# One-hot ready semaphores per pair of ring slots, and the second layer's transposed-weight evacuation on one engine with one semaphore

A Trainium2 kernel in raw Bass, reviewed for correctness before it was run.

## The reference

~~~python
import numpy as np
import jax
import jax.numpy as jnp
def _softmax(x, axis=-1):
    return jax.nn.softmax(x, axis=axis)
def _gelu(x):
    return jax.nn.gelu(x, approximate=True)
def _silu(x):
    return jax.nn.silu(x)
def _sigmoid(x):
    return jax.nn.sigmoid(x)
def _layernorm(x, axis=-1, eps=1e-05):
    m = jnp.mean(x, axis=axis, keepdims=True)
    v = jnp.var(x, axis=axis, keepdims=True)
    return (x - m) / jnp.sqrt(v + eps)
def _scatter_add(tgt, idx, src, axis=0):
    return tgt.at[idx].add(src)
def _segment_sum(src, seg, n):
    return jax.ops.segment_sum(src, seg, n)
kernel_name = 'mk_gnn_ffn_d1_gnn_r8_9b7e7c'
def setup_inputs(seed: int=0):
    np.random.seed(seed)
    _w = jnp.asarray
    def _rec_inputs():
        import jax
        import jax.numpy as jnp
        _gk = jax.random.key(seed)
        x = -0.0001126 + 1 * jax.random.normal(jax.random.fold_in(_gk, 1), (1250, 768), jnp.float32)
        _s = jax.random.randint(jax.random.fold_in(_gk, 2), (10000,), 0, 1250, jnp.int32)
        _d = jax.random.randint(jax.random.fold_in(_gk, 3), (10000,), 0, 1250, jnp.int32)
        _loop = jnp.arange(1250, dtype=jnp.int32)
        src = jnp.concatenate([_s, _d, _loop])
        dst = jnp.concatenate([_d, _s, _loop])
        _o = jnp.argsort(dst, stable=True)
        src = src[_o]
        dst = dst[_o]
        return (x, src, dst)
    x, src, dst = _rec_inputs()
    def _L0_gnn_setup():
        import jax, jax.numpy as jnp
        import numpy as np
        N_NODES = 1250
        NEG_SLOPE = 0.2
        EPS = 1e-16
        def gat_layer(x, W, att_src, att_dst, bias, src, dst, heads, out_ch, concat):
            n = x.shape[0]
            h = (x @ W.T).reshape(n, heads, out_ch)
            a_src = jnp.einsum('nhc,hc->nh', h, att_src)
            a_dst = jnp.einsum('nhc,hc->nh', h, att_dst)
            e = a_src[src] + a_dst[dst]
            e = jax.nn.leaky_relu(e, NEG_SLOPE)
            m = jax.ops.segment_max(e, dst, num_segments=n)
            ex = jnp.exp(e - m[dst])
            denom = jax.ops.segment_sum(ex, dst, num_segments=n)
            alpha = ex / (denom[dst] + EPS)
            msg = alpha[:, :, None] * h[src]
            out = jax.ops.segment_sum(msg, dst, num_segments=n)
            if concat:
                out = out.reshape(n, heads * out_ch)
            else:
                out = out.mean(axis=1)
            return out + bias
        key = jax.random.key(seed)
        ks = jax.random.split(key, 12)
        x = jax.random.normal(ks[0], (N_NODES, 768), dtype=jnp.float32)
        edge_index = jax.random.randint(ks[1], (2, 20000), 0, N_NODES, dtype=jnp.int64)
        s1 = 1.0 / np.sqrt(768.0)
        W1 = jax.random.normal(ks[2], (8 * 128, 768), dtype=jnp.float32) * s1
        att_src1 = jax.random.normal(ks[3], (8, 128), dtype=jnp.float32) * (1.0 / np.sqrt(128.0))
        att_dst1 = jax.random.normal(ks[4], (8, 128), dtype=jnp.float32) * (1.0 / np.sqrt(128.0))
        b1 = jnp.zeros((8 * 128,), dtype=jnp.float32)
        s2 = 1.0 / np.sqrt(1024.0)
        W2 = jax.random.normal(ks[5], (1 * 768, 1024), dtype=jnp.float32) * s2
        att_src2 = jax.random.normal(ks[6], (1, 768), dtype=jnp.float32) * (1.0 / np.sqrt(768.0))
        att_dst2 = jax.random.normal(ks[7], (1, 768), dtype=jnp.float32) * (1.0 / np.sqrt(768.0))
        b2 = jnp.zeros((768,), dtype=jnp.float32)
        return {'x': x, 'edge_index': edge_index, 'W1': W1, 'att_src1': att_src1, 'att_dst1': att_dst1, 'b1': b1, 'W2': W2, 'att_src2': att_src2, 'att_dst2': att_dst2, 'b2': b2}
    _L0_gnn_all = _L0_gnn_setup()
    _L0_gnn_in = {k: v for k, v in _L0_gnn_all.items() if k in ('W1', 'att_src1', 'att_dst1', 'b1', 'W2', 'att_src2', 'att_dst2', 'b2')}
    del _L0_gnn_all
    def _L0_ffn_setup():
        import jax, jax.numpy as jnp
        import numpy as np
        ATOM = {'vm': 0, 'im': 1, 'cm': 2, 'sc': 3, 'cc': 4}
        TASK_PAIRS = [('vm', 'sc'), ('vm', 'cc'), ('im', 'sc'), ('im', 'cc'), ('cm', 'sc'), ('cm', 'cc')]
        SRC_IDX = np.array([[ATOM[l], ATOM[r]] for l, r in TASK_PAIRS], dtype=np.int32)
        DST_IDX = np.array([[ATOM[r], ATOM[l]] for l, r in TASK_PAIRS], dtype=np.int32)
        NCLS = 6
        NATOMS = 5
        def _l2norm(x, eps=1e-12):
            return x / jnp.clip(jnp.linalg.norm(x, axis=-1, keepdims=True), eps)
        key = jax.random.key(seed)
        ks = jax.random.split(key, 12)
        B, NPATCH, D, H = (64, 197, 768, 384)
        std = 0.02
        x = jax.random.normal(ks[0], (B, NCLS + NPATCH, D), dtype=jnp.float32)
        fc1_w = jax.random.normal(ks[1], (H, D), dtype=jnp.float32) * std
        fc1_b = jnp.zeros((H,), jnp.float32)
        fc2_w = jax.random.normal(ks[2], (D, H), dtype=jnp.float32) * std
        fc2_b = jnp.zeros((D,), jnp.float32)
        gate_pair = jax.random.normal(ks[3], (NCLS, 2, D), dtype=jnp.float32) * std
        atom_in_w = jax.random.normal(ks[4], (NATOMS, H, D), dtype=jnp.float32) * std
        atom_in_b = jax.random.normal(ks[5], (NATOMS, H), dtype=jnp.float32) * std
        atom_out_w = jax.random.normal(ks[6], (NATOMS, D, H), dtype=jnp.float32) * std
        atom_out_b = jax.random.normal(ks[7], (NATOMS, D), dtype=jnp.float32) * std
        balance_bias = jnp.zeros((NCLS, 2), jnp.float32)
        return {'x': x, 'fc1_w': fc1_w, 'fc1_b': fc1_b, 'fc2_w': fc2_w, 'fc2_b': fc2_b, 'gate_pair': gate_pair, 'atom_in_w': atom_in_w, 'atom_in_b': atom_in_b, 'atom_out_w': atom_out_w, 'atom_out_b': atom_out_b, 'balance_bias': balance_bias}
    _L0_ffn_all = _L0_ffn_setup()
    _L0_ffn_in = {k: v for k, v in _L0_ffn_all.items() if k in ('fc1_w', 'fc1_b', 'fc2_w', 'fc2_b', 'gate_pair', 'atom_in_w', 'atom_in_b', 'atom_out_w', 'atom_out_b', 'balance_bias')}
    del _L0_ffn_all
    return {'x': x, 'src': src, 'dst': dst, 'L0_gnn_W1': _L0_gnn_in['W1'], 'L0_gnn_att_src1': _L0_gnn_in['att_src1'], 'L0_gnn_att_dst1': _L0_gnn_in['att_dst1'], 'L0_gnn_b1': _L0_gnn_in['b1'], 'L0_gnn_W2': _L0_gnn_in['W2'], 'L0_gnn_att_src2': _L0_gnn_in['att_src2'], 'L0_gnn_att_dst2': _L0_gnn_in['att_dst2'], 'L0_gnn_b2': _L0_gnn_in['b2'], 'L0_ffn_fc1_w': _L0_ffn_in['fc1_w'], 'L0_ffn_fc1_b': _L0_ffn_in['fc1_b'], 'L0_ffn_fc2_w': _L0_ffn_in['fc2_w'], 'L0_ffn_fc2_b': _L0_ffn_in['fc2_b'], 'L0_ffn_gate_pair': _L0_ffn_in['gate_pair'], 'L0_ffn_atom_in_w': _L0_ffn_in['atom_in_w'], 'L0_ffn_atom_in_b': _L0_ffn_in['atom_in_b'], 'L0_ffn_atom_out_w': _L0_ffn_in['atom_out_w'], 'L0_ffn_atom_out_b': _L0_ffn_in['atom_out_b'], 'L0_ffn_balance_bias': _L0_ffn_in['balance_bias']}
def reference(x, src, dst, L0_gnn_W1, L0_gnn_att_src1, L0_gnn_att_dst1, L0_gnn_b1, L0_gnn_W2, L0_gnn_att_src2, L0_gnn_att_dst2, L0_gnn_b2, L0_ffn_fc1_w, L0_ffn_fc1_b, L0_ffn_fc2_w, L0_ffn_fc2_b, L0_ffn_gate_pair, L0_ffn_atom_in_w, L0_ffn_atom_in_b, L0_ffn_atom_out_w, L0_ffn_atom_out_b, L0_ffn_balance_bias):
    import jax
    import jax.numpy as jnp
    def _L0_gnn_ref(x, edge_index, W1, att_src1, att_dst1, b1, W2, att_src2, att_dst2, b2):
        import jax, jax.numpy as jnp
        import numpy as np
        N_NODES = 1250
        NEG_SLOPE = 0.2
        EPS = 1e-16
        def gat_layer(x, W, att_src, att_dst, bias, src, dst, heads, out_ch, concat):
            n = x.shape[0]
            h = (x @ W.T).reshape(n, heads, out_ch)
            a_src = jnp.einsum('nhc,hc->nh', h, att_src)
            a_dst = jnp.einsum('nhc,hc->nh', h, att_dst)
            e = a_src[src] + a_dst[dst]
            e = jax.nn.leaky_relu(e, NEG_SLOPE)
            m = jax.ops.segment_max(e, dst, num_segments=n)
            ex = jnp.exp(e - m[dst])
            denom = jax.ops.segment_sum(ex, dst, num_segments=n)
            alpha = ex / (denom[dst] + EPS)
            msg = alpha[:, :, None] * h[src]
            out = jax.ops.segment_sum(msg, dst, num_segments=n)
            if concat:
                out = out.reshape(n, heads * out_ch)
            else:
                out = out.mean(axis=1)
            return out + bias
        src, dst = (edge_index[0], edge_index[1])
        h = gat_layer(x, W1, att_src1, att_dst1, b1, src, dst, heads=8, out_ch=128, concat=True)
        h = jax.nn.relu(h)
        out = gat_layer(h, W2, att_src2, att_dst2, b2, src, dst, heads=1, out_ch=768, concat=True)
        return out
    def _L0_ffn_ref(x, fc1_w, fc1_b, fc2_w, fc2_b, gate_pair, atom_in_w, atom_in_b, atom_out_w, atom_out_b, balance_bias):
        import jax, jax.numpy as jnp
        import numpy as np
        ATOM = {'vm': 0, 'im': 1, 'cm': 2, 'sc': 3, 'cc': 4}
        TASK_PAIRS = [('vm', 'sc'), ('vm', 'cc'), ('im', 'sc'), ('im', 'cc'), ('cm', 'sc'), ('cm', 'cc')]
        SRC_IDX = np.array([[ATOM[l], ATOM[r]] for l, r in TASK_PAIRS], dtype=np.int32)
        DST_IDX = np.array([[ATOM[r], ATOM[l]] for l, r in TASK_PAIRS], dtype=np.int32)
        NCLS = 6
        NATOMS = 5
        def _l2norm(x, eps=1e-12):
            return x / jnp.clip(jnp.linalg.norm(x, axis=-1, keepdims=True), eps)
        src = jnp.asarray(SRC_IDX)
        dst = jnp.asarray(DST_IDX)
        D = x.shape[-1]
        H = atom_in_w.shape[1]
        cls_tokens = x[:, :NCLS]
        patch_tokens = x[:, NCLS:]
        patch_out = jax.nn.gelu(patch_tokens @ fc1_w.T + fc1_b, approximate=False) @ fc2_w.T + fc2_b
        gate_in = _l2norm(cls_tokens.astype(jnp.float32))
        gate_w = _l2norm(gate_pair.astype(jnp.float32))
        gate_logits = jnp.einsum('bnd,nrd->bnr', gate_in, gate_w) + balance_bias[None]
        route_probs = jax.nn.softmax(gate_logits, axis=-1)
        chosen_route = jnp.argmax(route_probs, axis=-1)
        hid_all = jax.nn.gelu(jnp.einsum('bnd,ahd->bnah', cls_tokens, atom_in_w) + atom_in_b[None, None], approximate=False)
        sh_pair = hid_all[:, jnp.arange(NCLS)[:, None], src, :]
        route_out_w = atom_out_w[dst.reshape(-1)].reshape(NCLS, 2, D, H)
        route_candidates = jnp.einsum('bnrh,nrdh->bnrd', sh_pair, route_out_w) + atom_out_b[dst][None]
        chosen_w = jnp.take_along_axis(route_probs, chosen_route[..., None], axis=-1)
        chosen_cand = jnp.take_along_axis(route_candidates, chosen_route[:, :, None, None], axis=2)[:, :, 0]
        cls_out = chosen_cand * chosen_w.astype(chosen_cand.dtype)
        return jnp.concatenate([cls_out, patch_out], axis=1)
    edge_index = jnp.stack([src, dst])
    x = x + _L0_gnn_ref(_layernorm(x, axis=-1), edge_index, L0_gnn_W1, L0_gnn_att_src1, L0_gnn_att_dst1, L0_gnn_b1, L0_gnn_W2, L0_gnn_att_src2, L0_gnn_att_dst2, L0_gnn_b2)
    x = x + _L0_ffn_ref(_layernorm(x, axis=-1)[None], L0_ffn_fc1_w, L0_ffn_fc1_b, L0_ffn_fc2_w, L0_ffn_fc2_b, L0_ffn_gate_pair, L0_ffn_atom_in_w, L0_ffn_atom_in_b, L0_ffn_atom_out_w, L0_ffn_atom_out_b, L0_ffn_balance_bias)[0]
    return x
_drawn_inputs = setup_inputs
def setup_inputs(seed=0):
    import zlib
    import numpy as np
    out = dict(_drawn_inputs(seed))
    spreads = {'L0_gnn_b1': (0.0, 0.1),
     'L0_gnn_b2': (0.0, 0.1),
     'L0_ffn_fc1_b': (0.0, 0.334),
     'L0_ffn_fc2_b': (0.0, 0.1),
     'L0_ffn_balance_bias': (0.0, 0.8)}
    factors = {'L0_gnn_att_dst1': 5.077,
     'L0_gnn_att_src2': 7.814,
     'L0_gnn_att_dst2': 64.0,
     'L0_ffn_gate_pair': 64.0,
     'L0_ffn_atom_in_w': 8.0,
     'L0_ffn_atom_in_b': 30.805,
     'L0_ffn_atom_out_w': 8.0,
     'L0_ffn_atom_out_b': 64.0}
    for name, (base, spread) in spreads.items():
        noise = np.random.default_rng([zlib.crc32(name.encode()), seed]).standard_normal(out[name].shape)
        drawn = base * np.exp(spread * noise) if base else spread * noise
        out[name] = jnp.asarray(drawn.astype(out[name].dtype))
    for name, factor in factors.items():
        out[name] = (out[name] * factor).astype(out[name].dtype)
    return out
~~~

## The kernel before

This version passed the check below.

Parts that the change does not touch are left out, as marked.

~~~python
from contextlib import ExitStack
import concourse.bass as bass
from concourse import mybir
F32 = mybir.dt.float32
F32R = mybir.dt.float32r
F16 = mybir.dt.float16
I32 = mybir.dt.int32
ACT = mybir.ActivationFunctionType
ALU = mybir.AluOpType
RMAX = bass.bass_isa.ReduceOp.max
N, D = 1250, 768
H, C = 8, 128
HC = H * C
FH = 384
NE = 21250
NP = 125
NT = N // NP
NG = NT // 2
GW = 2 * NP
CE = 125
NCH = NE // CE
NS = NCH // 2
NQ = (NS + 1) // 2
CLOSE = 16
RING = 4
KD, KC, KF = D // 128, HC // 128, FH // 128
HALF = D // 2
NCLS, NATOM = 6, 5
SLOPE = 0.2
EPS = 1e-16
LN_EPS = 1e-5
NORM_EPS = 1e-12
FLOOR = -1e29
BANKS3 = [(0, 500), (500, 500), (1000, 250)]
TBANK = [0, 1, 6, 7, 0]
TFREE = [0, -3, -2, -1, 1]
ATOM_SRC = [(0, 3), (0, 4), (1, 3), (1, 4), (2, 3), (2, 4)]
def ds(start, size):
    return bass.ds(start, size)
def alone(engine):
# ... lines 41 to 51 left out
def gnn_ffn_kernel(nc, x, src_cols, dst_cols, dst_rows, W1, W1T, as1T, ad1T, b1c, W2, W2T, as2T, ad2T,
                   b2, fc1T, fc1b, fc2T, fc2b, gate_pair, atom_inT, atom_inb, atom_outT, atom_outb,
                   balance, out):
    h1_d = nc.dram_tensor("h1_scratch", (N, HC), F32).ap()
    row_d = nc.dram_tensor("src_logit_rows", (H, 2, N), F32).ap()
    lc_d = nc.dram_tensor("log_count_scratch", (N, N), F32).ap()
    ctx = ExitStack()
    with ctx:
        def sb(name, shape, dt=F32, where=ctx):
            return where.enter_context(nc.sbuf_tensor(name, shape, dt))
        def sem(name):
            return ctx.enter_context(nc.semaphore(name))
# ... lines 64 to 100 left out
        LC = sb("LC", [NP, NT, N])
# ... lines 102 to 144 left out
        PT = [sb(f"PT{s}", [NP, NT, GW], F32, p3) for s in range(2)]
# ... lines 146 to 149 left out
        L = [sb(f"L{r}", [NP, N], F32, p3) for r in range(4)]
# ... lines 151 to 207 left out
        p4.close()
        bank = [ctx.enter_context(nc.psum_tensor(f"bank{b}", [128, 512], F32)) for b in range(8)]
        consts_made = sem("consts_made")
        att_in, w1n_in, w1_in, w2n_in, w2_in = (sem(n) for n in ("att_in", "w1n_in", "w1_in", "w2n_in", "w2_in"))
        ffn_in, bias_in, edges_in = sem("ffn_in"), sem("bias_in"), sem("edges_in")
        attz_set = sem("attz_set")
        wattp, watt_done = sem("wattp"), sem("watt_done")
        x_in = [sem(f"x_in{p}") for p in range(2)]
        stat_step, rstd_ready, xn_ready, xt_full, xT_ready = (
            sem(n) for n in ("stat_step", "rstd_ready", "xn_ready", "xt_full", "xT_ready"))
        logit_full, logit_rows, column_full, logit_done, h1_full, h1_out = (
            sem(n) for n in ("logit_full", "logit_rows", "column_full", "logit_done", "h1_full", "h1_out"))
        h1_stored = [sem(f"h1_stored{p}") for p in range(2)]
        rows_stored = sem("rows_stored")
        span_step, span_max, spans_ready = sem("span_step"), sem("span_max"), sem("spans_ready")
        oh_ready = [sem(f"oh_ready{a}") for a in range(RING)]
        oh_used = [sem(f"oh_used{a}") for a in range(RING)]
        cnt_full, ln_done, lc_done, lc_stored = (sem(n) for n in ("cnt_full", "ln_done", "lc_done", "lc_stored"))
        head_in = [sem(f"head_in{q}") for q in range(2)]
        asb_in = [sem(f"asb_in{q}") for q in range(2)]
        nadh_done, stt_done, max_done, nm_ready = (sem(n) for n in ("nadh_done", "stt_done", "max_done", "nm_ready"))
        exp_done, tb_full, tb_evac, agg_done = (sem(n) for n in ("exp_done", "tb_full", "tb_evac", "agg_done"))
        dn_done, rden_ready, rdb_full, rdb_ready = (sem(n) for n in ("dn_done", "rden_ready", "rdb_full", "rdb_ready"))
        mul_done, relu_done = sem("mul_done"), sem("relu_done")
        tile_ready, h2_full, h2a_done, h2b_done = (sem(n) for n in ("tile_ready", "h2_full", "h2a_done", "h2b_done"))
        row_full, row_out = sem("row_full"), sem("row_out")
        lct_in = [sem(f"lct_in{j}") for j in range(2)]
        stt5, max5, nm5_ready, exp5 = sem("stt5"), sem("max5"), sem("nm5_ready"), sem("exp5")
        t5_full, t5_even, t5_odd = sem("t5_full"), sem("t5_even"), sem("t5_odd")
        y_full, y_evac = sem("y_full"), sem("y_evac")
        dn5_done, rden5_done, agg5 = sem("dn5_done"), sem("rden5_done"), sem("agg5")
        x5_in = [sem(f"x5_in{j}") for j in range(2)]
        xb_done = [sem(f"xb_done{j}") for j in range(2)]
        x2_done = [sem(f"x2_done{j}") for j in range(2)]
        ln_step, y_ready = sem("ln_step"), sem("y_ready")
        x2f_done = [sem(f"x2f_done{j}") for j in range(2)]
        hid_full, gelu_done, ffn_full = sem("hid_full"), sem("gelu_done"), sem("ffn_full")
        out_done = [sem(f"out_done{j}") for j in range(2)]
        out_stored = [sem(f"out_stored{j}") for j in range(2)]
        atom_in_sem = [sem(f"atom_in_sem{i}") for i in range(3)]
        atom_used, cls_in, hid_done = sem("atom_used"), sem("cls_in"), sem("hid_done")
        tokT_done, tok_saved, cand_read = sem("tokT_done"), sem("tok_saved"), sem("cand_read")
        pick_zero, pick_done, gate_step, cls_done, cls_stored = (
            sem(n) for n in ("pick_zero", "pick_done", "gate_step", "cls_done", "cls_stored"))
        gate_exp, gate_root = sem("gate_exp"), sem("gate_root")
# ... lines 253 to 257 left out
        def _(sp):
            def load_x(p, t):
                sp.dma_start(xin[p][:, :], x[ds(t * NP, NP), :]).then_inc(x_in[p], 16)
            def store_h1(p, i):
                sp.wait_ge(h1_out, 2 * i + (p + 1))
                sp.dma_start(h1_d[ds((2 * i + p) * NP, NP), :], h1st[p][:, :]).then_inc(h1_stored[p], 16)
            def store_lc(p, i):
                sp.wait_ge(lc_done, 2 * i + (p + 1))
                sp.dma_start(lc_d[ds((2 * i + p) * NP, NP), :], LC[:, ds(2 * i + p, 1), :]
                             .rearrange("p t n -> p (t n)")).then_inc(lc_stored, 16)
            sp.dma_start(dsr[:, :], dst_rows).then_inc(edges_in, 16)
# ... lines 269 to 372 left out
        def _(pool):
# ... lines 374 to 379 left out
            pool.iota(iota16[:, :], pattern=[[1, N]], base=0, channel_multiplier=0,
                      allow_small_or_imprecise_dtypes=True).then_inc(consts_made, 1)
            pool.iota(tlo[:, :], pattern=[[NP, NT]], base=0, channel_multiplier=0,
                      allow_small_or_imprecise_dtypes=True).then_inc(consts_made, 1)
            pool.iota(cidx[:, 0:1], pattern=[[0, 1]], base=NS, channel_multiplier=-1,
                      allow_small_or_imprecise_dtypes=True).then_inc(consts_made, 1)
            pool.iota(cidx[:, 1:2], pattern=[[0, 1]], base=1, channel_multiplier=1,
                      allow_small_or_imprecise_dtypes=True).then_inc(consts_made, 1)
            pool.memset(powers[:, 0:1], -0.5).then_inc(powers_set, 1)
            pool.memset(powers[:, 1:4], 0.5).then_inc(powers_set, 1)
# ... lines 390 to 433 left out
        def _(act):
# ... lines 435 to 495 left out
            def rdb_copy(hh, k, first=False, last=False):
# ... lines 497 to 503 left out
                i = (k - lag) % 2
                act.copy(rdb[i][:, :], bank[4 + i][:, 0:GW]).then_inc(rdb_ready, 1)
            def relu(hh, k, first=False, last=False):
                lag = 4
# ... lines 508 to 515 left out
                act.activation(hT[:, ds(h, 1), g * GW:(g + 1) * GW].rearrange("c h n -> c (h n)"),
                               tmp[(k - lag) % 2][:, :], ACT.Relu, bias=b1_sb[:, ds(h, 1)], scale=1.0
                               ).then_inc(relu_done, 1)
            def step(hh, k, **at_end):
                evac(hh, k, **at_end)
                rdb_copy(hh, k, **at_end)
                if not (at_end.get("first") and k == 0):
                    exp(hh, k, **at_end)
                relu(hh, k, **at_end)
# ... lines 525 to 527 left out
            for k in range(2 * NG):
                step(0, k, first=True)
            with act.Fori(1, H // 2) as hh:
                for k in range(2 * NG):
                    step(hh, k)
            step(H // 2 - 1, 2 * NG, last=True)
            act.wait_ge(w2_in, 16)
            act.wait_ge(watt_done, 5)
# ... lines 536 to 539 left out
            for k in range(2 * NG + 1, 2 * NG + 4):
                step(H // 2 - 1, k, last=True)
            act.wait_ge(max_done, NT * H)
            act.wait_ge(lc_stored, 16 * NT)
            act.wait_ge(relu_done, NG * H)
            act.wait_ge(agg_done, NG * H)
            def tile_of_hT(p, i):
                freed(act, h2_full, 2 * i + (p - 1))
                act.copy(h1Tt_hi[p][:, :, :], hT[:, :, ds((2 * i + p) * NP, NP)]).then_inc(tile_ready, 1)
            def h2_out(p, i):
                act.wait_ge(h2_full, 2 * i + (p + 1))
                act.copy(h2[:, ds(2 * i + p, 1), 0:HALF].rearrange("p t n -> p (t n)"),
                         bank[2 * p][0:NP, 0:HALF]).then_inc(h2a_done, 1)
            tile_of_hT(0, 0)
            tile_of_hT(1, 0)
            with act.Fori(0, NG - 1) as i:
                for p in range(2):
                    h2_out(p, i)
                    tile_of_hT(p, i + 1)
            def exp_5(i):
                act.wait_ge(nm5_ready, i + 1)
                for j in range(2):
                    e = act.activation(L5[j][:, :], L5[j][:, :], ACT.Exp, bias=nm5[:, j:j + 1], scale=1.0,
                                       accum_out=den5[:, j:j + 1])
                e.then_inc(exp5, 1)
            def evac_5(i, first=False):
                for b in range(0, 5, 2):
                    act.wait_ge(t5_full, 5 * i + b + 1)
                    if b == 0 and not first:
                        act.wait_ge(agg5, 2 * i)
                    act.copy(PT5[:, 2 * b:2 * b + 2, :],
                             bank[0][0:NP, 0:2 * GW].rearrange("p (s n) -> p s n", s=2)).then_inc(t5_even, 1)
            def ffn_5(i, tokens=False):
                for c in range(3):
                    act.wait_ge(y_full, 3 * i + c + 1)
                    act.copy(yT[:, 2 * c:2 * c + 2, :, :], bank[(c + 1) % 2][:, 0:2 * GW]
                             .rearrange("p (k j n) -> p k j n", k=2, j=2)).then_inc(y_evac, 1)
                if tokens:
                    act.wait_ge(y_evac, 3)
                    act.copy(tokT[:, :, :], yT[:, :, 0, 0:NCLS]).then_inc(tokT_done, 1)
                act.wait_ge(hid_full, i + 1)
                for m in range(KF):
                    g = act.activation(gT[:, m, :], bank[6 + m // 2][:, (m % 2) * GW:(m % 2 + 1) * GW], ACT.Gelu,
                                       bias=fc1b_sb[:, m:m + 1], scale=1.0)
                g.then_inc(gelu_done, 1)
            def hidden_of_atoms(group, atoms_from, atoms_to):
                for a in range(atoms_from, atoms_to):
# ... lines 587 to 592 left out
            for p in range(2):
                h2_out(p, NG - 1)
            evac_5(0, first=True)
            exp_5(1)
            evac_5(1)
            ffn_5(0, tokens=True)
            act.wait_ge(cls_in, 16 * 15)
            hidden_of_atoms(0, 0, 3)
# ... lines 601 to 610 left out
            evac_5(4)
            ffn_5(3)
            ffn_5(4)
        @block.tensor
        def _(pe):
            def add_chunks(a, first=False):
                for b, (c0, w) in enumerate(BANKS3):
                    mm = pe.matmul(bank[b][0:NP, 0:w], ohd[a][:, :], ohs[a][:, c0:c0 + w],
                                   start=first, stop=False, skip_group_check=True)
                mm.then_inc(oh_used[a], 1)
            def count_edges(p, i):
                count = pe.value_load(spans[0:1, ds(2 * i + (NT + p), 1)], min_val=2, max_val=NQ)
                before = pe.value_load(spans[0:1, ds(2 * i + (2 * NT + p), 1)], min_val=0, max_val=NQ * NT)
                freed(pe, ln_done, 2 * i + p)
                for a in range(RING):
                    pe.wait_ge(oh_ready[a], before + 1)
                    add_chunks(a, first=(a == 0))
                with pe.Fori(1, count) as c:
                    for a in range(RING):
                        pe.wait_ge(oh_ready[a], before + c + 1)
                        add_chunks(a)
                for b, (c0, w) in enumerate(BANKS3):
                    mm = pe.matmul(bank[b][0:NP, 0:CLOSE], zeros16[:, 0:NP], iota16[:, 0:CLOSE],
                                   start=False, stop=True, skip_group_check=True)
                mm.then_inc(cnt_full, 1)
            pe.wait_ge(consts_made, 5)
            pe.wait_ge(spans_ready, 1)
            count_edges(0, 0)
            count_edges(1, 0)
            pe.wait_ge(w1n_in, 16)
            pe.wait_ge(attz_set, 3)
            for b in range(2):
                for h in range(H):
                    mm = pe.matmul(bank[6 + b][0:2 * H, 0:HALF], attz[:, h, :], w1n_sb[:, h, b * HALF:(b + 1) * HALF],
                                   start=(h == 0), stop=(h == H - 1))
# ... lines 646 to 773 left out
            for k in range(2 * NG, 2 * NG + 2):
                step(H // 2 - 1, k, last=True)
            pe.wait_ge(mul_done, NG * H)
            pe.wait_ge(rdb_ready, NG * H)
            pe.wait_ge(tb_evac, NG * NG * H)
            def second_features(p, i):
# ... lines 780 to 782 left out
                for part, (rows, weights, split) in enumerate(((h1Tt_hi, w2_hi, w2_hi_done), (h1Tt_hi, w2_lo, w2_lo_done),
                                                               (h1Tt_lo, w2_hi, None))):
                    if part == 2:
                        pe.wait_ge(tile_lo_done, 2 * i + (p + 1))
                    for k in range(KC):
                        if part < 2 and p == 0 and isinstance(i, int) and i == 0:
                            pe.wait_ge(split, k + 1)
                        for b, (c0, w) in enumerate(((0, HALF), (HALF, HALF + 2))):
                            mm = pe.matmul(bank[2 * p + b][0:NP, 0:w], rows[p][:, k, :], weights[:, k, c0:c0 + w],
                                           start=(part == 0 and k == 0), stop=(part == 2 and k == KC - 1))
                mm.then_inc(h2_full, 1)
            def spread_logits(p, i):
                pe.wait_ge(h2b_done, 2 * i + (p + 1))
                freed(pe, row_out, 2 * i + (p - 1))
                pe.matmul(bank[4 + p][0:NP, 0:NP], as2c[p][:, 0:1].to_broadcast([NP, NP]), ident[0:NP, 0:NP],
                          start=True, stop=True).then_inc(row_full, 1)
            second_features(0, 0)
            second_features(1, 0)
# ... lines 801 to 804 left out
                second_features(1, i)
                spread_logits(0, i)
            spread_logits(1, NG - 2)
            for k in range(KC):
                mm = pe.matmul(bank[6][0:NP, 0:GW], watt2[:, k, 0:1].to_broadcast([128, NP]), hT[:, k, N - GW:N],
                               start=(k == 0), stop=(k == KC - 1))
            mm.then_inc(row_full, 1)
            second_features(0, NG - 1)
            second_features(1, NG - 1)
            pe.wait_ge(row_out, NT - 1)
            pe.wait_ge(h2a_done, NT)
            pe.wait_ge(h2b_done, NT)
            def turn_5(i):
                pe.wait_ge(exp5, i + 1)
                for b in range(5):
                    out, before = ((t5_even, 3 * i), (t5_odd, 2 * i))[b % 2]
                    if b >= 2:
                        pe.wait_ge(out, before + b // 2)
                    elif i > 0:
                        pe.wait_ge(out, before)
                        if i > 1:
                            pe.wait_ge(y_evac, 3 * (i - 1))
                    for s in range(2):
                        for j in range(2):
                            mm = pe.transpose(bank[b % 2][0:NP, (2 * s + j) * NP:(2 * s + j + 1) * NP],
                                              L5[j][:, (2 * b + s) * NP:(2 * b + s + 1) * NP], ident[0:NP, 0:NP])
                    mm.then_inc(t5_full, 1)
            def aggregate_5(i, j):
                if j == 0:
                    pe.wait_ge(t5_even, 3 * i + 3)
                    pe.wait_ge(t5_odd, 2 * i + 2)
                freed(pe, x2_done[j], i)
                for b in range(2):
                    for s in range(NT):
                        mm = pe.matmul(bank[2 + 2 * j + b][0:NP, 0:HALF], PT5[:, s, j * NP:(j + 1) * NP],
                                       h2[:, s, b * HALF:(b + 1) * HALF], start=(s == 0), stop=(s == NT - 1))
                mm.then_inc(agg5, 1)
            def turn_y(i):
                pe.wait_ge(y_ready, 2 * i + 2)
                for c in range(3):
                    if c < 2:
                        if i < NG - 1:
                            pe.wait_ge(*((t5_odd, 2 * i + 4), (t5_even, 3 * i + 6))[c])
                    else:
                        pe.wait_ge(y_evac, 3 * i + 1)
                    for kk in range(2):
                        for j in range(2):
                            k = 2 * c + kk
                            mm = pe.transpose(bank[(c + 1) % 2][:, (2 * kk + j) * NP:(2 * kk + j + 1) * NP],
                                              y5[j][:, k * 128:(k + 1) * 128], ident[0:NP, 0:NP])
                    mm.then_inc(y_full, 1)
            def ffn_up(i, atoms=range(0)):
                pe.wait_ge(y_evac, 3 * i + 3)
                freed(pe, out_done[1], i)
                for a in atoms:
                    pe.wait_ge(tokT_done, 1)
                    pe.wait_ge(atom_in_sem[a % 3], 16 * (a // 3 + 1))
                    w = atom_w[a % 3][:, :].rearrange("p (k n) -> p k n", k=KD)
# ... lines 863 to 868 left out
                for m in range(KF):
                    for k in range(KD):
                        mm = pe.matmul(bank[6 + m // 2][:, (m % 2) * GW:(m % 2 + 1) * GW],
                                       fc1_sb[:, k, m * 128:(m + 1) * 128],
                                       yT[:, k, :, :].rearrange("p j n -> p (j n)"),
# ... lines 874 to 924 left out
        def _(dve):
# ... lines 926 to 930 left out
            dve.wait_ge(consts_made, 8)
            dve.tensor_scalar(a1[:, :], tlo[:, :], cmax[:, 0:1], None, ALU.is_le).then_inc(span_step, 1)
            dve.tensor_scalar(a2[:, :], tlo[:, :], float(NP - 1), cmin[:, 0:1], ALU.add, ALU.is_ge
                              ).then_inc(span_step, 1)
            dve.wait_ge(span_step, 4)
            dve.tensor_tensor(a3[:, :], a1[:, :], a2[:, :], ALU.mult).then_inc(span_step, 1)
            dve.wait_ge(span_step, 5)
            dve.tensor_scalar(vv[:, 0:NT], a3[:, :], cidx[:, 0:1], None, ALU.mult).then_inc(span_step, 1)
            dve.tensor_scalar(vv[:, NT:2 * NT], a3[:, :], cidx[:, 1:2], None, ALU.mult).then_inc(span_step, 1)
            dve.memset(srcf[:, NCH:NCH + 6], -1.0)
            dve.memset(dstf[:, NCH:NCH + 6], -1.0)
            dve.tensor_copy(srcf[:, 0:NCH], srci[:, :])
            dve.tensor_copy(dstf[:, 0:NCH], dsti[:, :]).then_inc(span_step, 1)
            for a in range(RING):
                dve.memset(ohd[a][:, :], 0.0).then_inc(oh_used[a], 1)
            dve.wait_ge(span_max, 1)
            dve.tensor_scalar(sp0[:, 0:NT], vr[0:1, 0:NT], -1.0, float(NS), ALU.mult, ALU.add).then_inc(span_step, 1)
            dve.wait_ge(span_step, 9)
            dve.tensor_scalar(sp0[:, 0:NT], sp0[:, 0:NT], float(NS - 1), None, ALU.min).then_inc(span_step, 1)
            dve.wait_ge(span_step, 10)
            dve.tensor_tensor(hi0[:, :], vr[0:1, NT:2 * NT], sp0[:, 0:NT], ALU.subtract).then_inc(span_step, 1)
            dve.wait_ge(span_step, 11)
            dve.tensor_scalar(hi0[:, :], hi0[:, :], 1.0, 0.5, ALU.max, ALU.mult).then_inc(span_step, 1)
            dve.wait_ge(span_step, 12)
            dve.tensor_scalar(hi0[:, :], hi0[:, :], 0.25, None, ALU.add).then_inc(span_step, 1)
            dve.wait_ge(span_step, 13)
            dve.tensor_scalar(hi0[:, :], hi0[:, :], 2.0 ** 23, None, ALU.add).then_inc(span_step, 1)
            dve.wait_ge(span_step, 14)
            dve.tensor_scalar(sp0[:, NT:2 * NT], hi0[:, :], -2.0 ** 23, 2.0, ALU.add, ALU.max).then_inc(span_step, 1)
            dve.memset(sp0[:, 2 * NT:2 * NT + 1], 0.0).then_inc(span_step, 1)
            for t in range(1, NT):
                dve.wait_ge(span_step, 15 + t)
                dve.tensor_tensor(sp0[:, 2 * NT + t:2 * NT + t + 1], sp0[:, 2 * NT + t - 1:2 * NT + t],
                                  sp0[:, NT + t - 1:NT + t], ALU.add).then_inc(span_step, 1)
            dve.wait_ge(span_step, 15 + NT)
            dve.tensor_copy(spans[:, :], sp0[:, :]).then_inc(spans_ready, 1)
            def one_hots(p, i):
                start = dve.value_load(spans[0:1, ds(2 * i + p, 1)], min_val=0, max_val=NS - 1)
                count = dve.value_load(spans[0:1, ds(2 * i + (NT + p), 1)], min_val=2, max_val=NQ)
                before = dve.value_load(spans[0:1, ds(2 * i + (2 * NT + p), 1)], min_val=0, max_val=NQ * NT)
                with dve.Fori(0, count) as c:
                    pair = (start + 2 * c).with_bounds(min_val=0, max_val=NS + 1)
                    for a in range(RING):
                        dve.wait_ge(oh_used[a], before + c + 1)
                        dve.tensor_scalar(ohs[a][:, :], iota16[:, :], srcf[:, ds(2 * pair + a, 1)], None,
                                          ALU.is_equal)
                        dve.tensor_scalar(ohd[a][:, :], iota16[:, ds((2 * i + p) * NP, NP)],
                                          dstf[:, ds(2 * pair + a, 1)], None, ALU.is_equal
                                          ).then_inc(oh_ready[a], 1)
            def mend(p, i):
                dve.wait_ge(ln_done, 2 * i + (p + 1))
                v = LC[:, ds(2 * i + p, 1), :].rearrange("p t n -> p (t n)")
                dve.scalar_tensor_tensor(v, v, 1e30, v, ALU.mult, ALU.min).then_inc(lc_done, 1)
            def statistics(p, i):
                t = 2 * i + p
                dve.wait_ge(x_in[p], 16 * (i + 1))
                for b in range(2):
                    s = dve.bn_stats(stats[p][:, b, :], xin[p][:, b * HALF:(b + 1) * HALF])
                s.then_inc(stat_step, 1)
                dve.wait_ge(stat_step, 3 * t + 1)
                alone(dve)
                dve.bn_aggr(mv[p][:, :], stats[p][:, :, :]).then_inc(stat_step, 1)
                dve.wait_ge(stat_step, 3 * t + 2)
                dve.tensor_scalar(var[p][:, :], mv[p][:, 1:2], LN_EPS, None, ALU.add).then_inc(stat_step, 1)
            def normalise(p, i):
                t = 2 * i + p
# ... lines 997 to 1000 left out
            def logits_out(p, i):
                t = 2 * i + p
                dve.wait_ge(logit_full, t + 1)
                dve.tensor_copy(tile_rows[p][:, :], bank[5][0:2 * H, 0:NP])
                dve.tensor_copy(rows1[:, 0, ds(t * NP, NP)], bank[5][0:H, 0:NP])
                dve.tensor_scalar(rows1[:, 1, ds(t * NP, NP)], bank[5][0:H, 0:NP], SLOPE, None, ALU.mult
                                  ).then_inc(logit_rows, 1)
                dve.tensor_tensor(xT_lo[p][:, :, :], xT[p][:, :, :], xT_hi[p][:, :, :].bitcast(F32), ALU.subtract
                                  ).then_inc(xT_lo_done, 1)
            def logit_columns_out(p, i):
                t = 2 * i + p
                dve.wait_ge(column_full, t + 1)
                dve.tensor_scalar(nad1[:, :, ds(t, 1)].rearrange("p h t -> p (h t)"),
                                  bank[5][0:NP, 128 + H:128 + 2 * H], SLOPE - 1.0, None, ALU.mult
                                  ).then_inc(logit_done, 1)
            dve.wait_ge(spans_ready, 1)
# ... lines 1017 to 1097 left out
            def multiply(hh, k, first=False, last=False):
# ... lines 1099 to 1106 left out
                i = (k - lag) % 2
                dve.tensor_tensor(tmp[i][:, :], bank[2 + i][:, 0:GW], rdb[i][:, :], ALU.mult).then_inc(mul_done, 1)
            def step(hh, k, **at_end):
                logits(hh, k, **at_end)
# ... lines 1111 to 1136 left out
            def row_of(source, t, start, width):
                dve.wait_ge(row_full, t + 1)
                dve.tensor_copy(asb2[:, 0, ds(start, width)], source[0:NP, 0:width])
                dve.tensor_scalar(asb2[:, 1, ds(start, width)], source[0:NP, 0:width], SLOPE, None, ALU.mult
                                  ).then_inc(row_out, 1)
            def tile_row(p, i):
                row_of(bank[4 + p], 2 * i + p, (2 * i + p) * NP, NP)
            def tile_lower(p, i):
                dve.wait_ge(tile_ready, 2 * i + (p + 1))
                dve.tensor_tensor(h1Tt_lo[p][:, :, :], hT[:, :, ds((2 * i + p) * NP, NP)],
                                  h1Tt_hi[p][:, :, :].bitcast(F32), ALU.subtract).then_inc(tile_lo_done, 1)
            tile_lower(0, 0)
# ... lines 1149 to 1161 left out
            tile_row(1, NG - 2)
            row_of(bank[6], NT - 2, N - GW, GW)
            def reciprocals_5(i):
                dve.wait_ge(exp5, i + 1)
                dve.tensor_scalar(dn5[:, :], den5[:, :], EPS, None, ALU.add).then_inc(dn5_done, 1)
                dve.wait_ge(dn5_done, i + 1)
                dve.reciprocal(rden5[:, :], dn5[:, :]).then_inc(rden5_done, 1)
            def logits_5(i, first=False):
                for j in range(2):
                    if not first:
                        dve.wait_ge(t5_full, 5 * i)
                        alone(dve)
                    dve.scalar_tensor_tensor(L5[j][:, :], asb2[:, 1, :], nad2[:, 2 * i + j:2 * i + j + 1],
                                             asb2[:, 0, :], ALU.add, ALU.max).then_inc(stt5, 1)
                for j in range(2):
                    dve.wait_ge(stt5, 2 * i + (j + 1))
                    dve.wait_ge(lct_in[j], 16 * (i + 1))
                    alone(dve)
                    dve.tensor_tensor_reduce(out=L5[j][:, :], in0=L5[j][:, :], in1=LCt[j][:, :], scale=1.0,
                                             scalar=-3e38, op0=ALU.add, op1=ALU.max,
                                             accum_out=mx5[:, j:j + 1]).then_inc(max5, 1)
                dve.wait_ge(max5, 2 * i + 2)
                dve.tensor_scalar(nm5[:, :], mx5[:, :], FLOOR, -1.0, ALU.max, ALU.mult).then_inc(nm5_ready, 1)
            def weights_out(i):
                for b in (1, 3):
                    dve.wait_ge(t5_full, 5 * i + b + 1)
                    if b == 1 and i > 0:
                        dve.wait_ge(agg5, 2 * i)
                    dve.tensor_copy(PT5[:, 2 * b:2 * b + 2, :],
                                    bank[1][0:NP, 0:2 * GW].rearrange("p (s n) -> p s n", s=2)).then_inc(t5_odd, 1)
            def norm_5(i, j, first=False):
                n = 3 * (2 * i + j)
                dve.wait_ge(agg5, 2 * i + (j + 1))
                dve.wait_ge(xb_done[j], i + 1)
                dve.wait_ge(rden5_done, i + 1)
                if not first:
                    dve.wait_ge(x2f_done[j], i)
                for b in range(2):
                    c = slice(b * HALF, (b + 1) * HALF)
                    s = dve.scalar_tensor_tensor(x2[j][:, c], bank[2 + 2 * j + b][0:NP, 0:HALF], rden5[:, j:j + 1],
                                                 x5[j][:, c], ALU.mult, ALU.add)
                s.then_inc(x2_done[j], 1)
                dve.wait_ge(x2_done[j], i + 1)
                for b in range(2):
                    s = dve.bn_stats(stats5[j][:, b, :], x2[j][:, b * HALF:(b + 1) * HALF])
# ... lines 1207 to 1210 left out
                dve.wait_ge(ln_step, n + 2)
                dve.tensor_scalar(var5[j][:, :], mv5[j][:, 1:2], LN_EPS, None, ALU.add).then_inc(ln_step, 1)
                dve.wait_ge(rstd5_ready, 2 * i + (j + 1))
                if not first:
                    dve.wait_ge(y_full, 3 * i)
                dve.tensor_scalar(y5[j][:, :], x2[j][:, :], mv5[j][:, 0:1], rstd5[j][:, 0:1],
                                  ALU.subtract, ALU.mult).then_inc(y_ready, 1)
# ... lines 1218 to 1227 left out
            def link(ins):
                steps[0] += 1
                ins.then_inc(gate_step, 1)
                dve.wait_ge(gate_step, steps[0])
            def save_tokens():
                dve.wait_ge(y_ready, 1)
                dve.tensor_copy(tok_y[:, :], y5[0][0:NCLS, :])
                dve.tensor_copy(tok_x[:, :], x2[0][0:NCLS, :]).then_inc(tok_saved, 1)
            def gate_logits():
# ... lines 1237 to 1244 left out
                dve.wait_ge(gate_root, 1)
                link(dve.tensor_scalar(nr[:, :], sr[:, :], NORM_EPS, None, ALU.max))
                link(dve.tensor_scalar(lg[0][:, :], nr[:, 1:3], nr[:, 0:1], None, ALU.mult))
                link(dve.reciprocal(lg[1][:, :], lg[0][:, :]))
                link(dve.tensor_tensor(lg[2][:, :], dots[:, :], lg[1][:, :], ALU.mult))
                link(dve.tensor_tensor(lg[0][:, :], lg[2][:, :], bal[:, :], ALU.add))
                link(dve.tensor_reduce(g1[0][:, :], lg[0][:, :], mybir.AxisListType.X, ALU.max))
                link(dve.tensor_scalar(lg[1][:, :], lg[0][:, :], g1[0][:, 0:1], None, ALU.subtract))
            def gate_weights():
                dve.wait_ge(gate_exp, 1)
                link(dve.tensor_reduce(g1[1][:, :], lg[2][:, :], mybir.AxisListType.X, ALU.add))
                link(dve.reciprocal(g1[2][:, :], g1[1][:, :]))
                link(dve.tensor_scalar(lg[3][:, :], lg[2][:, :], g1[2][:, 0:1], None, ALU.mult))
                link(dve.tensor_tensor(g1[3][:, :], lg[3][:, 1:2], lg[3][:, 0:1], ALU.is_gt))
                link(dve.tensor_scalar(g1[4][:, :], g1[3][:, :], -1.0, 1.0, ALU.mult, ALU.add))
# ... lines 1260 to 1266 left out
                        dve.tensor_copy(pick[:, a_to, :, n], hid[:, a_from * KF:(a_from + 1) * KF, n]
                                        ).then_inc(pick_done, 1)
            def add_route(r, used, weight):
                dve.wait_ge(atom_used, used)
                for b in range(2):
                    c = slice(b * HALF, (b + 1) * HALF)
                    s = dve.tensor_tensor(cw[:, r, c], bank[6 + b][0:NCLS, 0:HALF], bo[:, r, c], ALU.add)
                s.then_inc(cand_read, 1)
                dve.wait_ge(cand_read, 2 - r)
                return dve.scalar_tensor_tensor(tok_x[:, :], cw[:, r, :], weight[:, 0:1], tok_x[:, :],
                                                ALU.mult, ALU.add)
            dve.wait_ge(row_out, NT - 1)
            logits_5(0, first=True)
            for p in range(2):
                h2_out(p, NG - 1)
            weights_out(0)
            reciprocals_5(0)
            logits_5(1)
            norm_5(0, 0, first=True)
            save_tokens()
            weights_out(1)
            norm_5(0, 1, first=True)
            reciprocals_5(1)
            logits_5(2)
            gate_logits()
            for j in range(2):
                norm_5(1, j)
                out_5(0, j, first=True)
            weights_out(2)
            reciprocals_5(2)
            logits_5(3)
            for j in range(2):
                norm_5(2, j)
                out_5(1, j)
            weights_out(3)
            pick_hidden()
            gate_weights()
            reciprocals_5(3)
            logits_5(4)
            for j in range(2):
                norm_5(3, j)
                out_5(2, j)
            weights_out(4)
            link(add_route(1, NATOM + 3, g1[5]))
            reciprocals_5(4)
            for j in range(2):
                norm_5(4, j)
                out_5(3, j)
            add_route(0, NATOM + 5, g1[0]).then_inc(cls_done, 1)
            for j in range(2):
                out_5(4, j)
def kernel(**inputs):
    import numpy as np
    import concourse.bacc as bacc
    from concourse.bass_utils import run_bass_kernel_spmd
    a = {k: np.asarray(v) for k, v in inputs.items()}
    W1, W2 = a["L0_gnn_W1"], a["L0_gnn_W2"]
    fed = {
# ... lines 1325 to 1351 left out
    for name, value in fed.items():
        value = np.ascontiguousarray(value)
        arrays[f"in_{name}"] = value
        args.append(nc.dram_tensor(f"in_{name}", value.shape, mybir.dt.from_np(value.dtype), kind="ExternalInput").ap())
    out = nc.dram_tensor("out_0", (N, D), F32, kind="ExternalOutput").ap()
# ... lines 1357 to 1360 left out
~~~

## The change

The edge-counting phase signals finished one-hot tiles once per pair of ring slots instead of once per slot, so the Vector engine issues fewer increments and the Tensor engine takes fewer waits. In the second attention layer, the Scalar engine now copies all five transposed weight blocks of a node group from PSUM into `PT5`. Previously the Vector engine took the two odd blocks. A single counter, `t5_evac`, replaces `t5_even` and `t5_odd`, and the Vector engine's program loses `weights_out`.

~~~diff
--- before.py
+++ after.py
@@ -219,9 +219,9 @@
             sem(n) for n in ("logit_full", "logit_rows", "column_full", "logit_done", "h1_full", "h1_out"))
         h1_stored = [sem(f"h1_stored{p}") for p in range(2)]
         rows_stored = sem("rows_stored")
         span_step, span_max, spans_ready = sem("span_step"), sem("span_max"), sem("spans_ready")
-        oh_ready = [sem(f"oh_ready{a}") for a in range(RING)]
+        oh_ready = [sem(f"oh_ready{pair}") for pair in range(RING // 2)]
         oh_used = [sem(f"oh_used{a}") for a in range(RING)]
         cnt_full, ln_done, lc_done, lc_stored = (sem(n) for n in ("cnt_full", "ln_done", "lc_done", "lc_stored"))
         head_in = [sem(f"head_in{q}") for q in range(2)]
         asb_in = [sem(f"asb_in{q}") for q in range(2)]
@@ -232,10 +232,9 @@
         tile_ready, h2_full, h2a_done, h2b_done = (sem(n) for n in ("tile_ready", "h2_full", "h2a_done", "h2b_done"))
         row_full, row_out = sem("row_full"), sem("row_out")
         lct_in = [sem(f"lct_in{j}") for j in range(2)]
         stt5, max5, nm5_ready, exp5 = sem("stt5"), sem("max5"), sem("nm5_ready"), sem("exp5")
-        t5_full, t5_even, t5_odd = sem("t5_full"), sem("t5_even"), sem("t5_odd")
-        y_full, y_evac = sem("y_full"), sem("y_evac")
+        t5_full, t5_evac, y_full, y_evac = sem("t5_full"), sem("t5_evac"), sem("y_full"), sem("y_evac")
         dn5_done, rden5_done, agg5 = sem("dn5_done"), sem("rden5_done"), sem("agg5")
         x5_in = [sem(f"x5_in{j}") for j in range(2)]
         xb_done = [sem(f"xb_done{j}") for j in range(2)]
         x2_done = [sem(f"x2_done{j}") for j in range(2)]
@@ -562,14 +561,14 @@
                     e = act.activation(L5[j][:, :], L5[j][:, :], ACT.Exp, bias=nm5[:, j:j + 1], scale=1.0,
                                        accum_out=den5[:, j:j + 1])
                 e.then_inc(exp5, 1)
             def evac_5(i, first=False):
-                for b in range(0, 5, 2):
+                for b in range(5):
                     act.wait_ge(t5_full, 5 * i + b + 1)
                     if b == 0 and not first:
                         act.wait_ge(agg5, 2 * i)
                     act.copy(PT5[:, 2 * b:2 * b + 2, :],
-                             bank[0][0:NP, 0:2 * GW].rearrange("p (s n) -> p s n", s=2)).then_inc(t5_even, 1)
+                             bank[b % 2][0:NP, 0:2 * GW].rearrange("p (s n) -> p s n", s=2)).then_inc(t5_evac, 1)
             def ffn_5(i, tokens=False):
                 for c in range(3):
                     act.wait_ge(y_full, 3 * i + c + 1)
                     act.copy(yT[:, 2 * c:2 * c + 2, :, :], bank[(c + 1) % 2][:, 0:2 * GW]
@@ -622,13 +621,15 @@
                 count = pe.value_load(spans[0:1, ds(2 * i + (NT + p), 1)], min_val=2, max_val=NQ)
                 before = pe.value_load(spans[0:1, ds(2 * i + (2 * NT + p), 1)], min_val=0, max_val=NQ * NT)
                 freed(pe, ln_done, 2 * i + p)
                 for a in range(RING):
-                    pe.wait_ge(oh_ready[a], before + 1)
+                    if a % 2 == 0:
+                        pe.wait_ge(oh_ready[a // 2], before + 1)
                     add_chunks(a, first=(a == 0))
                 with pe.Fori(1, count) as c:
                     for a in range(RING):
-                        pe.wait_ge(oh_ready[a], before + c + 1)
+                        if a % 2 == 0:
+                            pe.wait_ge(oh_ready[a // 2], before + c + 1)
                         add_chunks(a)
                 for b, (c0, w) in enumerate(BANKS3):
                     mm = pe.matmul(bank[b][0:NP, 0:CLOSE], zeros16[:, 0:NP], iota16[:, 0:CLOSE],
                                    start=False, stop=True, skip_group_check=True)
@@ -816,13 +817,12 @@
             pe.wait_ge(h2b_done, NT)
             def turn_5(i):
                 pe.wait_ge(exp5, i + 1)
                 for b in range(5):
-                    out, before = ((t5_even, 3 * i), (t5_odd, 2 * i))[b % 2]
                     if b >= 2:
-                        pe.wait_ge(out, before + b // 2)
+                        pe.wait_ge(t5_evac, 5 * i + (b - 1))
                     elif i > 0:
-                        pe.wait_ge(out, before)
+                        pe.wait_ge(t5_evac, 5 * i)
                         if i > 1:
                             pe.wait_ge(y_evac, 3 * (i - 1))
                     for s in range(2):
                         for j in range(2):
@@ -830,10 +830,9 @@
                                               L5[j][:, (2 * b + s) * NP:(2 * b + s + 1) * NP], ident[0:NP, 0:NP])
                     mm.then_inc(t5_full, 1)
             def aggregate_5(i, j):
                 if j == 0:
-                    pe.wait_ge(t5_even, 3 * i + 3)
-                    pe.wait_ge(t5_odd, 2 * i + 2)
+                    pe.wait_ge(t5_evac, 5 * i + 5)
                 freed(pe, x2_done[j], i)
                 for b in range(2):
                     for s in range(NT):
                         mm = pe.matmul(bank[2 + 2 * j + b][0:NP, 0:HALF], PT5[:, s, j * NP:(j + 1) * NP],
@@ -843,9 +842,9 @@
                 pe.wait_ge(y_ready, 2 * i + 2)
                 for c in range(3):
                     if c < 2:
                         if i < NG - 1:
-                            pe.wait_ge(*((t5_odd, 2 * i + 4), (t5_even, 3 * i + 6))[c])
+                            pe.wait_ge(t5_evac, 5 * i + (9 + c))
                     else:
                         pe.wait_ge(y_evac, 3 * i + 1)
                     for kk in range(2):
                         for j in range(2):
@@ -973,11 +972,12 @@
                     for a in range(RING):
                         dve.wait_ge(oh_used[a], before + c + 1)
                         dve.tensor_scalar(ohs[a][:, :], iota16[:, :], srcf[:, ds(2 * pair + a, 1)], None,
                                           ALU.is_equal)
-                        dve.tensor_scalar(ohd[a][:, :], iota16[:, ds((2 * i + p) * NP, NP)],
-                                          dstf[:, ds(2 * pair + a, 1)], None, ALU.is_equal
-                                          ).then_inc(oh_ready[a], 1)
+                        made = dve.tensor_scalar(ohd[a][:, :], iota16[:, ds((2 * i + p) * NP, NP)],
+                                                 dstf[:, ds(2 * pair + a, 1)], None, ALU.is_equal)
+                        if a % 2 == 1:
+                            made.then_inc(oh_ready[a // 2], 1)
             def mend(p, i):
                 dve.wait_ge(ln_done, 2 * i + (p + 1))
                 v = LC[:, ds(2 * i + p, 1), :].rearrange("p t n -> p (t n)")
                 dve.scalar_tensor_tensor(v, v, 1e30, v, ALU.mult, ALU.min).then_inc(lc_done, 1)
@@ -1181,15 +1181,8 @@
                                              scalar=-3e38, op0=ALU.add, op1=ALU.max,
                                              accum_out=mx5[:, j:j + 1]).then_inc(max5, 1)
                 dve.wait_ge(max5, 2 * i + 2)
                 dve.tensor_scalar(nm5[:, :], mx5[:, :], FLOOR, -1.0, ALU.max, ALU.mult).then_inc(nm5_ready, 1)
-            def weights_out(i):
-                for b in (1, 3):
-                    dve.wait_ge(t5_full, 5 * i + b + 1)
-                    if b == 1 and i > 0:
-                        dve.wait_ge(agg5, 2 * i)
-                    dve.tensor_copy(PT5[:, 2 * b:2 * b + 2, :],
-                                    bank[1][0:NP, 0:2 * GW].rearrange("p (s n) -> p s n", s=2)).then_inc(t5_odd, 1)
             def norm_5(i, j, first=False):
                 n = 3 * (2 * i + j)
                 dve.wait_ge(agg5, 2 * i + (j + 1))
                 dve.wait_ge(xb_done[j], i + 1)
@@ -1278,36 +1271,32 @@
             dve.wait_ge(row_out, NT - 1)
             logits_5(0, first=True)
             for p in range(2):
                 h2_out(p, NG - 1)
-            weights_out(0)
             reciprocals_5(0)
             logits_5(1)
-            norm_5(0, 0, first=True)
-            save_tokens()
-            weights_out(1)
-            norm_5(0, 1, first=True)
+            for j in range(2):
+                norm_5(0, j, first=True)
+                if j == 0:
+                    save_tokens()
             reciprocals_5(1)
             logits_5(2)
             gate_logits()
             for j in range(2):
                 norm_5(1, j)
                 out_5(0, j, first=True)
-            weights_out(2)
             reciprocals_5(2)
             logits_5(3)
             for j in range(2):
                 norm_5(2, j)
                 out_5(1, j)
-            weights_out(3)
             pick_hidden()
             gate_weights()
             reciprocals_5(3)
             logits_5(4)
             for j in range(2):
                 norm_5(3, j)
                 out_5(2, j)
-            weights_out(4)
             link(add_route(1, NATOM + 3, g1[5]))
             reciprocals_5(4)
             for j in range(2):
                 norm_5(4, j)
~~~

## The check

The check is the build for the chip, then a run in the instruction-level simulator with its race detector on. The run must end, and the outputs must be finite and agree with the reference within bounds. The ways it can end:

A. it passes
B. a data race: two accesses to the same memory (SBUF, PSUM or DRAM) that nothing orders, a PSUM bank conflict among them
C. a semaphore race: a wait that different increments can meet, or an increment or clear that is not ordered with a wait and can change what the wait sees
D. deadlock or hang: instructions wait on each other for ever, whether the build finds the cycle, the simulator stops, or the run times out
E. NaN or inf turns up in an output or on the way
F. wrong values: finite, but they differ from the reference by more than the check allows
G. a read of memory that was never written or still holds another tile's data, or an access out of bounds
H. the build refuses the kernel: no space, an operand or instruction that the hardware rules do not allow, or a check of the builder such as low-precision accumulation
I. the chip stops the program with an error

## The review, before the run

**One-hot ring.** The Vector engine writes `ohs[a]` and `ohd[a]`; TensorE reads them in `add_chunks(a)`. `made.then_inc(oh_ready[a // 2], 1)` sits on the write of the odd slot's `ohd`. VectorE is a strict FIFO, so all four writes of the pair precede it. The earlier version already let one increment cover an unmarked `ohs` write.

Each pair semaphore gains one per trip. After trip c of a tile it reads `before + c + 1`, the value TensorE waits for, both at c = 0 and inside `pe.Fori(1, count)`. Slots 1 and 3 are read after the even slot's wait, on the same in-order engine.

Reuse is still guarded per slot by `oh_used[a]`. A cycle would need slot 1 of trip c to wait for TensorE work of trip c. It waits only for `add_chunks(1)` of trip c-1, so there is none.

**Banks 0 and 1, transposes.** Block b goes to bank b % 2, and `t5_evac` reaches 5i + b + 1 after block b.
- b = 2, 3, 4 wait for 5i+1, 5i+2, 5i+3, which are the copies of blocks 0, 1, 2 from the same bank.
- b = 0, 1 with i > 0 wait for 5i, the whole previous group. `y_evac >= 3 * (i - 1)` covers `turn_y(i - 2)`.
- `turn_y(i)` c = 0 uses bank 1, last used by block 3 of group i+1. Its copy is number 5(i+1)+4 = 5i+9, as written.
- c = 1 uses bank 0, freed by copy 5i+10, as written. c = 2 waits for `y_evac` 3i+1.
- For i = NG-1, `aggregate_5` has already waited for every copy.

The Trainium skill (PSUM — Partial Sum Buffer) treats two engines in one bank and quadrant as a collision. No such overlap remains. The Vector engine's earlier bank 1 read in `h2_out` is closed by `pe.wait_ge(h2b_done, NT)` before `turn_5`.

**PT5.** It now has one writer. Block 0 waits for `agg5 >= 2 * i`, and program order extends that to blocks 1 to 4. The reader waits for `t5_evac >= 5 * i + 5`.

The odd regions are first written by a different engine, so memory reused from earlier phases matters. The first copy follows `t5_full`, which follows TensorE's waits on `h2a_done`, `h2b_done` and `row_out`. The Scalar engine therefore knows at least what the Vector engine knew at `weights_out(0)`.

**Deadlock.** ScalarE already blocked in `evac_5(i)` until block 4 was transposed, which required all five transposes. The two added copies lie inside that span and drop a dependency on the Vector engine. `logits_5(i + 1)` still waits for `t5_full` 5(i+1), which no longer needs the Vector engine at all.

**Ordering lost with t5_odd.** This place deserves the least trust. TensorE formerly learned through `t5_odd` that older Vector work had finished, for instance `out_5(i - 2, 1)` before `aggregate_5(i, 0)`. Each visible consumer has its own wait:
- banks 2 to 5: `freed(pe, x2_done[j], i)`;
- `y5`: `y_ready`;
- banks 6 and 7 in `ffn_up`: `freed(pe, out_done[1], i)`.

The TensorE code for the two routes is not shown. Route 0 is read after `out_5(3, 1)`, which no `t5_odd` value ever covered, so that code must already wait explicitly. Route 1 very likely shares it.

**Vector order.** `norm_5(0, 1)` now directly follows `save_tokens`. It carries its own waits on `agg5`, `xb_done`, `rden5_done` and `ln_step`, and the `ln_step` sequence is unchanged. `den5` is read in `reciprocals_5(i)` before `logits_5(i + 1)` lets ScalarE overwrite it.

**Safe in a line each.** Each changed counter has one incrementing engine. Shapes and slices match the old copies. ScalarE already copied the even blocks into the same tile, so dtype and numerics do not move. No visible use of the removed names or of `oh_ready[2]` remains.

A 88%, B 4%, C 1%, D 3%, E 0.5%, F 1%, G 0.5%, H 1.5%, I 0.5%

Forecast: A.

## The result

The version passed the check.

## Why

The check passed, so the run ended, no race or hang was reported, and the values agreed. The lines below give the reasons. The slips named with them are worked from the code and were not run.

**One-hot pairs.** The increment `made.then_inc(oh_ready[a // 2], 1)` is taken only when `a % 2 == 1`. It therefore sits on the last of four Vector writes: `ohs` and `ohd` of the even slot, then `ohs` and `ohd` of the odd slot. The Vector engine's queue is in order, so the increment stands for all four.

TensorE waits before the even slot, and the odd slot's matmuls come after that wait in TensorE's program. Each pair gains one count per trip, so `before + 1` and `before + c + 1` keep their meaning. With the increment on the even slot instead, TensorE could read the odd tiles before they were written. Reuse stays guarded slot by slot through `oh_used[a]`, which the change leaves alone.

**Banks 0 and 1 within a group.** Block b of group i goes to bank b % 2, and its copy is number 5i + b + 1 on `t5_evac`. Block b ≥ 2 must follow the copy of block b - 2, which is number 5i + b - 1. The line `pe.wait_ge(t5_evac, 5 * i + (b - 1))` says exactly that. One less would let a transpose overwrite a block that the Scalar engine had not yet copied.

**Banks 0 and 1 between groups.** With i > 0, blocks 0 and 1 wait for 5i, the last copy of the previous group. In `turn_y(i)` with i < NG - 1, c = 0 takes bank 1, last filled by block 3 of group i + 1, whose copy is 5(i + 1) + 4 = 5i + 9. Then c = 1 takes bank 0, freed by copy 5i + 10. `5 * i + (9 + c)` gives both. Keeping the old numbers `2 * i + 4` or `3 * i + 6` with the merged counter would have released the banks too early.

**PT5.** The Scalar engine is now its only writer in this phase. Block 0 waits for `agg5 >= 2 * i`, and program order carries that to the other four blocks. The reader waits for `5 * i + 5`, which is all five copies. Lower values would have let `aggregate_5` read blocks not yet copied.

**Progress.** Before the change, `evac_5(i)` already ended with block 4. TensorE transposes that after block 3, and block 3 needed the Vector engine's copy of block 1. The change replaces that dependency with the Scalar engine's own copy. In code order on the Scalar engine, the copy of block 1 now stands between those of blocks 0 and 2, and TensorE issues block 1 without waiting for any copy of its own group. No new cycle arises.

**Order once carried by `t5_odd`.** TensorE used to learn from that counter that earlier Vector work was done. The printed consumers have waits of their own: `freed(pe, x2_done[j], i)` for banks 2 to 5, `y_ready` for `y5`, and `freed(pe, out_done[1], i)` in `ffn_up`.

TensorE's matmuls for the two token routes are among the lines left out. The passing run indicates that they are ordered, but which line does it is not settled. The evidence also does not show what the change does to speed.

## On a chip

The pair signal relies on earlier Vector writes having landed when a later Vector instruction completes. The Trainium skill (VectorE: DVE Perf Modes) warns that the engine's drain between instructions is not a data-visibility fence, and the version before already relied on the same thing one instruction deep. No chip run is shown, so this and the timing remain open.

## The review in hindsight

The forecast was right. The deciding step was to number the copies on the merged counter, "`t5_evac` reaches 5i + b + 1 after block b", and then test every wait against the bank that the block uses. The deadlock step reached the right conclusion: it compared the new copies with waits that `evac_5` already made, rather than treating the move between engines as new. Its remark that `t5_full` 5(i+1) no longer needs the Vector engine at all went too far. `turn_5(i)` waits for `exp5`, which goes back to the Vector engine's `logits_5(i)`; what fell away is the need for the Vector engine's copies.

The review asked what else the removed counter had ordered, and this was the right place for doubt. It closed the banks and `y5` by quoted or named waits. For route 1 it stopped at "very likely shares it", an inference from route 0. That could not be closed from the printed lines, and the review kept 4% on a data race.

One step was brief, and the run gives no reason to doubt it. "The Scalar engine therefore knows at least what the Vector engine knew" was argued only through TensorE's waits before `turn_5`. It did not list who used the memory under `PT5` in earlier phases, and the allocation lines for `PT5` are left out. It rested instead on a comparison with the version before, which had passed.

## What to carry to other kernels

When two counters are merged into one, check that one in-order engine makes all the increments, then number every increment in program order and recompute each wait as the number of the last access it must follow, the waits in other functions on the same bank included. When a semaphore is removed, list what its waiter also learned from it about older work, and find a separate wait for each item. When one increment is to stand for several writes, put it on the last of them on an in-order engine, and place the wait before the first read, a weight load included. Whether the earlier writes have landed when the last one completes is a separate question for the chip, which a simulator run does not settle.
